# Scalar-engine layer-norm statistics: starting values and wait thresholds of the two semaphores that order the row-sum and squared-deviation passes

A Trainium2 kernel in raw Bass, reviewed for correctness before it was run.

## The reference

~~~python
import numpy as np
import jax
import jax.numpy as jnp
def _softmax(x, axis=-1):
    return jax.nn.softmax(x, axis=axis)
def _gelu(x):
    return jax.nn.gelu(x, approximate=True)
def _silu(x):
    return jax.nn.silu(x)
def _sigmoid(x):
    return jax.nn.sigmoid(x)
def _layernorm(x, axis=-1, eps=1e-5):
    m = jnp.mean(x, axis=axis, keepdims=True)
    v = jnp.var(x, axis=axis, keepdims=True)
    return (x - m) / jnp.sqrt(v + eps)
def _scatter_add(tgt, idx, src, axis=0):
    return tgt.at[idx].add(src)
def _segment_sum(src, seg, n):
    return jax.ops.segment_sum(src, seg, n)
kernel_name = 'mk_adj_resnorm_d1_adj_512_245d84'
def setup_inputs(seed: int = 0):
    np.random.seed(seed)
    _w = jnp.asarray
    def _rec_inputs():
        import jax
        import jax.numpy as jnp
        _gk = jax.random.key(seed)
        x = -0.0005963 + 1.001 * jax.random.normal(jax.random.fold_in(_gk, 1), (6144, 512), jnp.float32)
        _a = jax.random.bernoulli(jax.random.fold_in(_gk, 2), 0.00130208, (6144, 6144))
        _a = jnp.logical_or(_a, jnp.swapaxes(_a, -1, -2))
        _a = jnp.logical_or(_a, jnp.eye(6144, dtype=bool))
        adj = _a.astype(jnp.int32)
        return x, adj
    x, adj = _rec_inputs()
    def _L0_gnn_setup():
        import jax, jax.numpy as jnp
        import numpy as np
        N = 6144
        IN_F = 512
        H = 8
        DH = 64
        ALPHA = 0.2
        NEG = -1000000000.0
        key = jax.random.key(seed)
        k1, k2, k3, k4, k5 = jax.random.split(key, 5)
        x = jax.random.normal(k1, (N, IN_F), dtype=jnp.float32)
        adj = jax.random.randint(k2, (N, N), 0, 2, dtype=jnp.int32)
        W = jax.random.normal(k3, (H * DH, IN_F), dtype=jnp.float32) * (2.0 / (IN_F + H * DH)) ** 0.5
        b = jnp.zeros((H * DH,), dtype=jnp.float32)
        aw = jax.random.normal(k4, (H, DH, 2), dtype=jnp.float32) * (2.0 / (DH + 2)) ** 0.5
        return {'x': x, 'adj': adj, 'W': W, 'b': b, 'aw': aw}
    _L0_gnn_all = _L0_gnn_setup()
    _L0_gnn_in = {k: v for k, v in _L0_gnn_all.items() if k in ('W', 'b', 'aw', )}
    del _L0_gnn_all
    return {
        "x": x,
        "adj": adj,
        "L0_gnn_W": _L0_gnn_in["W"],
        "L0_gnn_b": _L0_gnn_in["b"],
        "L0_gnn_aw": _L0_gnn_in["aw"],
    }
def reference(x, adj, L0_gnn_W, L0_gnn_b, L0_gnn_aw):
    import jax
    import jax.numpy as jnp
    def _L0_gnn_ref(x, adj, W, b, aw):
        import jax, jax.numpy as jnp
        import numpy as np
        N = 6144
        IN_F = 512
        H = 8
        DH = 64
        ALPHA = 0.2
        NEG = -1000000000.0
        h = (x @ W.T + b).reshape(N, H, DH).transpose(1, 0, 2)
        a = jnp.einsum('hnd,hdk->hnk', h, aw)
        scores = jax.nn.leaky_relu(a[:, :, 0][:, :, None] + a[:, :, 1][:, None, :], ALPHA)
        mask = (adj > 0)[None, :, :]
        scores = jnp.where(mask, scores, NEG)
        p = jax.nn.softmax(scores, axis=2)
        p = jnp.where(mask, p, 0.0)
        out = jnp.einsum('hij,hjd->hid', p, h)
        out = out.transpose(1, 0, 2).reshape(N, H * DH)
        return out
    x = _layernorm(x + _L0_gnn_ref(x, adj, L0_gnn_W, L0_gnn_b, L0_gnn_aw), axis=-1)
    return x
_drawn_inputs = setup_inputs
def setup_inputs(seed=0):
    import zlib
    import numpy as np
    out = dict(_drawn_inputs(seed))
    spreads = {'L0_gnn_b': (0.0, 0.1)}
    factors = {}
    for name, (base, spread) in spreads.items():
        noise = np.random.default_rng([zlib.crc32(name.encode()), seed]).standard_normal(out[name].shape)
        drawn = base * np.exp(spread * noise) if base else spread * noise
        out[name] = jnp.asarray(drawn.astype(out[name].dtype))
    for name, factor in factors.items():
        out[name] = (out[name] * factor).astype(out[name].dtype)
    return out
~~~

## The kernel before

This version passed the check below.

~~~python
from contextlib import ExitStack
import concourse.bass as bass
from concourse import mybir
N, F_IN, HEADS, DH = 6144, 512, 8, 64
F_OUT = HEADS * DH
P = 128
TILES = N // P
KB = F_IN // P
CHUNK = 1024
CHUNKS = N // CHUNK
CT = CHUNK // P
COL = DH + 1
PAIR = 2 * COL
PER_BANK = 512 // PAIR
BANKS = -(-CT // PER_BANK)
GROUP = 8
GROUPS = TILES // GROUP
POOL_FIRST, POOL_REST = (7,), (3, 7)
DVE_FIRST = tuple(k for k in range(GROUP) if k not in POOL_FIRST)
DVE_REST = tuple(k for k in range(GROUP) if k not in POOL_REST)
POOL_FRAME = len(POOL_FIRST) + (GROUPS - 1) * len(POOL_REST)
DVE_FRAME = TILES - POOL_FRAME
MASKS_AT = ((0,), (1,), (2,), (3, 4), (5, 6), (7,))
HALF_STEP = 100.0
RAW = 2
ALPHA, EPS = 0.2, 1e-5
WORD_SCALE = 2.0 ** 22
PART_SCALE = 2.0 ** 14
LEAST_REST = 4 * 2.0 ** -24
TINY = 1e-30
def slot_count(i, slot, slots):
    return (i - slot) * (16 // slots) + 16
def mask_at(masks, g, k):
    at_k, which = (POOL_REST, 1) if k in POOL_REST else (DVE_REST, 0)
    return at(masks[which], g * len(at_k) + at_k.index(k), slice(None))
def made_before(g, at_first, at_rest, k):
    if isinstance(g, int) and g == 0:
        return at_first.index(k)
    return (g - 1) * len(at_rest) + (len(at_first) + at_rest.index(k))
def at(tensor, *index):
    keys = tuple(bass.ds(i, 1) if not isinstance(i, slice) else i for i in index)
    names = "abcdef"[:len(index)]
    ap = tensor[(slice(None),) + keys]
    return ap.rearrange(f"p {' '.join(names)} -> p ({' '.join(names)})")
def mask_pair(sb, name):
    return (sb(f"mask_bytes_{name}", [P, GROUPS * len(DVE_REST), CHUNK], mybir.dt.uint8),
            sb(f"mask_bf16_{name}", [P, GROUPS * len(POOL_REST), CHUNK], mybir.dt.bfloat16))
def project_block(nc, ctx, t, keep):
    dt, ALU, ACT, AX = mybir.dt, mybir.AluOpType, mybir.ActivationFunctionType, mybir.AxisListType
    f32, f16 = dt.float32, dt.float16
    def sb(name, shape, d=f32):
        return ctx.enter_context(nc.sbuf_tensor(name, shape, d))
    def sem(name):
        return ctx.enter_context(nc.semaphore(name))
    w_t = sb("w_t", [P, KB, F_OUT])
    att_w = sb("att_w", [P, KB, 2 * HEADS])
    bias_col = sb("bias_col", [P, KB])
    bias_row = sb("bias_row", [P, F_OUT])
    w_a = sb("w_a", [P, KB, 2 * HEADS])
    bias_a = sb("bias_a", [1, 2 * HEADS])
    ones = sb("ones", [1, P])
    ident = sb("ident", [P, P])
    XS = 2
    x_t = sb("x_t", [P, XS, KB, P])
    h = sb("h", [P, TILES, F_OUT])
    score = sb("score", [P, TILES, 2 * HEADS])
    h_max = sb("h_max", [P, TILES])
    part_max = sb("part_max", [P, HEADS + 1])
    all_max = sb("all_max", [P, HEADS + 1])
    h_bound = sb("h_bound", [P, 1])
    h_scale = sb("h_scale", [P, 1])
    arg = sb("arg", [P, 2, TILES * HEADS])
    expo = sb("expo", [P, 2, TILES * HEADS])
    lead = sb("lead", [P, 2, TILES * HEADS])
    g = sb("g", [P, TILES, HEADS])
    g_hi = sb("g_hi", [P, TILES, HEADS], f16)
    g_lo = sb("g_lo", [P, TILES, HEADS], f16)
    s_word = sb("s_word", [P, TILES * HEADS])
    s_rows = sb("s_rows", [P, 3, P])
    y = sb("y", [P, 2, F_OUT])
    g_big = y[:, 0, 0:TILES * HEADS].rearrange("p (t h) -> p t h", t=TILES)
    OUT_T = 4
    parts = sb("parts", [P, 2, HEADS, OUT_T, PAIR], f16)
    w_n = (parts[:, :, :, :, :].rearrange("p a h t c -> p (a h t c)")[:, 0:2 * KB * F_IN].bitcast(f32)
           .rearrange("p (fb k) -> p fb k", fb=KB))
    ps_h = [ctx.enter_context(nc.psum_tensor(f"ps_h{k}", [P, F_OUT], f32)) for k in range(2)]
    ps_a = [ctx.enter_context(nc.psum_tensor(f"ps_a{k}", [P, 512], f32)) for k in range(2)]
    ps_w = ctx.enter_context(nc.psum_tensor("ps_w", [P, 512], f32))
    weights_loaded, x_loaded = sem("weights_loaded"), [sem(f"x_loaded{k}") for k in range(XS)]
    consts_set, ident_set = sem("consts_set"), sem("ident_set")
    folded, fold_out = sem("folded"), sem("fold_out")
    projected, h_out, a_out, h_maxed = sem("projected"), sem("h_out"), sem("a_out"), sem("h_maxed")
    maxed, reduced, scale_set = sem("maxed"), sem("reduced"), sem("scale_set")
    args_set, exps_set, words_set = sem("args_set"), sem("exps_set"), sem("words_set")
    sp_waited = sem("sp_waited")
    leads_set, g_set = sem("leads_set"), sem("g_set")
    rows_turned, rows_out, rows_stored = sem("rows_turned"), sem("rows_out"), sem("rows_stored")
    y_set, hi_set, lo_set = sem("y_set"), sem("hi_set"), sem("lo_set")
    g_placed, parts_stored = sem("g_placed"), [sem(f"parts_stored{k}") for k in range(2)]
    raw0_loaded = [sem(f"raw0_loaded{k}") for k in range(RAW)]
    mask0_set, step_set = sem("mask0_set"), sem("step_set")
    x_tiles = t["x_t"].rearrange("(kb k) (t j) -> t k kb j", k=P, j=P)
    adj_tiles = t["adj_t"].rearrange("(t j) i -> t j i", j=P)
    LOADS = 5
    u_view = score[:, :, 0:HEADS]
    v_view = score[:, :, HEADS:2 * HEADS]
    with nc.Block() as block:
        @block.sync
        def _(sp):
            sp.dma_start(w_t[:, :, :], t["w_t"].rearrange("(kb k) f -> k kb f", k=P)).then_inc(weights_loaded, 16)
            sp.dma_start(w_n[:, :, :], t["w_n"].rearrange("(fb f) k -> f fb k", f=P)).then_inc(weights_loaded, 16)
            sp.dma_start(bias_col[:, :], t["b_col"]).then_inc(weights_loaded, 16)
            sp.dma_start(bias_row[:, :], t["b"].broadcast_to([P, F_OUT])).then_inc(weights_loaded, 16)
            sp.dma_start(att_w[:, :, :], t["att_w"].rearrange("(fb f) c -> f fb c", f=P)).then_inc(weights_loaded, 16)
            for k in range(XS):
                sp.dma_start(x_t[:, k, :, :], x_tiles[k]).then_inc(x_loaded[k], 16)
            with sp.Fori(1, TILES // XS) as n:
                for k in range(XS):
                    sp.wait_ge(projected, n * XS + (k + 1 - XS))
                    sp.dma_start(x_t[:, k, :, :], x_tiles[bass.ds(n * XS + k, 1)].rearrange("o k kb j -> (o k) kb j")
                                 ).then_inc(x_loaded[k], 16)
            sp.wait_ge(rows_out, 1)
            sp.dma_start(t["s_rows"].rearrange("(a r) j -> r a j", r=P), s_rows[:, :, :]).then_inc(rows_stored, 16)
            with sp.Fori(0, TILES // OUT_T // 2) as n:
                for k in range(2):
                    sp.wait_ge(lo_set, (n * 2 + k + 1) * OUT_T)
                    sp.sem_inc(sp_waited, 1)
                    sp.wait_ge(hi_set, (n * 2 + k + 1) * OUT_T)
                    sp.sem_inc(sp_waited, 1)
                    sp.wait_ge(g_placed, n * 4 + 2 * k + 2)
                    sp.sem_inc(sp_waited, 1)
                    sp.dma_start(
                        t["values"][:, :, bass.ds((n * 2 + k) * OUT_T, OUT_T), :].rearrange("h p t c -> p h (t c)"),
                        parts[:, k, :, :, :].rearrange("p h t c -> p h (t c)")).then_inc(parts_stored[k], 16)
            sp.wait_ge(rows_stored, 16)
            for k in range(2):
                sp.wait_ge(parts_stored[k], 16 * TILES // OUT_T // 2)
        @block.gpsimd
        def _(pool):
            nc.gpsimd.memset(keep["step"][:, :], -HALF_STEP).then_inc(step_set, 1)
            nc.gpsimd.memset(ones[:, :], 1.0).then_inc(consts_set, 1)
            nc.gpsimd.memset(ident[:, :], 0.0).then_inc(consts_set, 1)
            pool.wait_ge(consts_set, 2)
            nc.gpsimd.affine_select(out=ident[:, :], in_=ident[:, :], compare_op=ALU.not_equal, fill=1.0,
                                    base=0, pattern=[[-1, P]], channel_multiplier=1).then_inc(ident_set, 1)
            pool.wait_ge(maxed, 2)
            nc.gpsimd.partition_all_reduce(all_max[:, :], part_max[:, :], P, bass.bass_isa.ReduceOp.max
                                           ).then_inc(reduced, 1)
            pool.wait_ge(g_set, 3)
            def place(n, k):
                tiles = bass.ds((n * 2 + k) * OUT_T, OUT_T)
                for col, src in ((DH, g_hi), (COL + DH, g_lo)):
                    nc.gpsimd.tensor_copy(parts[:, k, :, :, col], src[:, tiles, :].rearrange("p t h -> p h t")
                                          ).then_inc(g_placed, 1)
            for k in range(2):
                place(0, k)
            with pool.Fori(1, TILES // OUT_T // 2) as n:
                for k in range(2):
                    pool.wait_ge(parts_stored[k], n * 16)
                    place(n, k)
        @block.scalar
        def _(act):
            act.wait_ge(folded, 1)
            nc.scalar.activation(w_a[:, :, :], ps_w[:, 0:KB * 2 * HEADS].rearrange("p (a c) -> p a c", a=KB),
                                 ACT.Copy).then_inc(fold_out, 1)
            nc.scalar.activation(bias_a[:, :], ps_w[0:1, 256:256 + 2 * HEADS], ACT.Copy).then_inc(fold_out, 1)
            def load_raw(i, k):
                act.dma_start(keep["raw"][:, k, :], adj_tiles[bass.ds(i, 1), :, 0:CHUNK].rearrange("o j i -> (o j) i")
                              ).then_inc(raw0_loaded[k], 16)
            def make_masks(g, reload):
                for k in range(GROUP):
                    i = g * GROUP + k
                    act.wait_ge(raw0_loaded[k % RAW], slot_count(i, k % RAW, RAW))
                    nc.scalar.activation(mask_at(keep["mask"][0], g, k), keep["raw"][:, k % RAW, :], ACT.Sigmoid,
                                         bias=keep["step"][:, 0:1], scale=2 * HALF_STEP).then_inc(mask0_set, 1)
                    if reload or k + RAW < GROUP:
                        act.wait_ge(mask0_set, i + 1)
                        load_raw(i + RAW, k % RAW)
            act.wait_ge(step_set, 1)
            for k in range(RAW):
                load_raw(k, k)
            with act.Fori(0, GROUPS - 1) as n:
                make_masks(n, True)
            make_masks(GROUPS - 1, False)
            act.wait_ge(args_set, 2)
            nc.scalar.activation(expo[:, 0, :], arg[:, 0, :], ACT.Exp, scale=ALPHA - 1.0).then_inc(exps_set, 1)
            nc.scalar.activation(expo[:, 1, :].rearrange("p (h t) -> p h t", h=HEADS),
                                 arg[:, 1, :].rearrange("p (t h) -> p h t", h=HEADS), ACT.Exp,
                                 scale=1.0 - ALPHA).then_inc(exps_set, 1)
            nc.scalar.activation(g[:, :, :], arg[:, 1, :].rearrange("p (t h) -> p t h", h=HEADS), ACT.Exp,
                                 scale=ALPHA).then_inc(exps_set, 1)
            act.wait_ge(rows_turned, 1)
            nc.scalar.activation(s_rows[:, :, :], ps_w[:, 0:3 * P].rearrange("p (a j) -> p a j", a=3), ACT.Copy
                                 ).then_inc(rows_out, 1)
            def leading(n, k, kk):
                i = n * 2 * OUT_T + k * OUT_T + kk
                act.wait_ge(y_set, i + 1)
                nc.scalar.activation(parts[:, k, :, kk, 0:DH], y[:, kk % 2, :].rearrange("p (h d) -> p h d", h=HEADS),
                                     ACT.Copy).then_inc(hi_set, 1)
            for k in range(2):
                for kk in range(OUT_T):
                    leading(0, k, kk)
            with act.Fori(1, TILES // OUT_T // 2) as n:
                for k in range(2):
                    act.wait_ge(parts_stored[k], n * 16)
                    for kk in range(OUT_T):
                        leading(n, k, kk)
        @block.vector
        def _(dve):
            def take(i, k):
                dve.wait_ge(projected, i + 1)
                nc.vector.tensor_tensor(at(h, i, slice(None)), ps_h[k][:, :], bias_row[:, :], ALU.add).then_inc(h_out, 1)
                nc.vector.tensor_copy(at(score, i, slice(None)), ps_a[k][:, 0:2 * HEADS]).then_inc(a_out, 1)
                dve.wait_ge(h_out, i + 1)
                nc.vector.tensor_reduce(h_max[:, bass.ds(i, 1)], at(h, i, slice(None)), AX.X, ALU.max,
                                        apply_absolute_value=True).then_inc(h_maxed, 1)
            dve.wait_ge(weights_loaded, 16 * LOADS)
            with dve.Fori(0, TILES // 2) as n:
                for k in range(2):
                    take(n * 2 + k, k)
            dve.wait_ge(a_out, TILES)
            dve.wait_ge(h_maxed, TILES)
            nc.vector.tensor_reduce(part_max[:, 0:HEADS], v_view.rearrange("p t h -> p h t"), AX.X, ALU.max
                                    ).then_inc(maxed, 1)
            nc.vector.tensor_reduce(part_max[:, HEADS:HEADS + 1], h_max[:, :], AX.X, ALU.max).then_inc(maxed, 1)
            dve.wait_ge(reduced, 1)
            v_max = all_max[:, 0:HEADS]
            nc.vector.tensor_tensor(lead[:, 0, :].rearrange("p (c h t) -> p c t h", c=CHUNKS, h=HEADS),
                                    u_view.rearrange("p (c t) h -> p c t h", c=CHUNKS),
                                    v_max.unsqueeze(1).unsqueeze(1).broadcast_to([P, CHUNKS, CT, HEADS]), ALU.add
                                    ).then_inc(scale_set, 1)
            nc.vector.tensor_tensor(arg[:, 1, :].rearrange("p (t h) -> p t h", h=HEADS), v_view,
                                    v_max.unsqueeze(1).broadcast_to([P, TILES, HEADS]), ALU.subtract).then_inc(args_set, 1)
            nc.vector.tensor_scalar(h_bound[:, :], all_max[:, HEADS:HEADS + 1], TINY, None, ALU.max).then_inc(scale_set, 1)
            dve.wait_ge(scale_set, 2)
            nc.vector.tensor_scalar(arg[:, 0, :], lead[:, 0, :], 0.0, None, ALU.max).then_inc(args_set, 1)
            nc.vector.reciprocal(keep["inv_bound"][:, :], h_bound[:, :]).then_inc(scale_set, 1)
            dve.wait_ge(scale_set, 3)
            nc.vector.tensor_scalar(h_scale[:, :], keep["inv_bound"][:, :], PART_SCALE, None, ALU.mult).then_inc(scale_set, 1)
            dve.wait_ge(exps_set, 3)
            words = (s_word, keep["r_word"])
            for a in range(2):
                nc.vector.tensor_scalar(arg[:, a, :], expo[:, a, :], WORD_SCALE, None, ALU.mult).then_inc(words_set, 1)
            nc.vector.tensor_scalar(g_big, g[:, :, :], PART_SCALE, None, ALU.mult).then_inc(g_set, 1)
            dve.wait_ge(words_set, 2)
            HALF = -65536
            for a in range(2):
                for out in (lead[:, a, :], words[a][:, :]):
                    nc.vector.tensor_scalar(out.bitcast(dt.int32), arg[:, a, :].bitcast(dt.int32), HALF, None,
                                            ALU.bitwise_and).then_inc(leads_set, 1)
            dve.wait_ge(g_set, 1)
            nc.vector.tensor_copy(g_hi[:, :, :], g_big).then_inc(g_set, 1)
            dve.wait_ge(leads_set, 4)
            for a in range(2):
                nc.vector.tensor_tensor(expo[:, a, :], arg[:, a, :], lead[:, a, :], ALU.subtract).then_inc(words_set, 1)
            dve.wait_ge(words_set, 4)
            for a in range(2):
                low = words[a][:, :].bitcast(f16).rearrange("p (n two) -> p n two", two=2)[:, :, 0]
                nc.vector.tensor_scalar(low, expo[:, a, :], LEAST_REST, None, ALU.max).then_inc(words_set, 1)
            dve.wait_ge(words_set, 6)
            nc.vector.tensor_scalar(keep["neg_r_word"][:, :], keep["r_word"][:, :], -1.0, None, ALU.mult
                                    ).then_inc(words_set, 1)
            dve.wait_ge(g_set, 2)
            nc.vector.tensor_tensor(g_lo[:, :, :], g_big, g_hi[:, :, :], ALU.subtract).then_inc(g_set, 1)
            dve.wait_ge(scale_set, 4)
            dve.wait_ge(g_set, 3)
            def value(i, k):
                nc.vector.scalar_tensor_tensor(
                    out=y[:, k % 2, :].rearrange("p (h d) -> p h d", h=HEADS),
                    in0=at(h, i, slice(None)).rearrange("p (h d) -> p h d", h=HEADS), scalar=h_scale[:, 0:1],
                    in1=at(g, i, slice(None)).unsqueeze(2).broadcast_to([P, HEADS, DH]),
                    op0=ALU.mult, op1=ALU.mult).then_inc(y_set, 1)
            def remainder(i, k, kk):
                dve.wait_ge(hi_set, i + 1)
                nc.vector.tensor_tensor(parts[:, k, :, kk, COL:COL + DH],
                                        y[:, kk % 2, :].rearrange("p (h d) -> p h d", h=HEADS),
                                        parts[:, k, :, kk, 0:DH], ALU.subtract).then_inc(lo_set, 1)
            def split(n, k):
                base = (n * 2 + k) * OUT_T
                for kk in range(OUT_T + 1):
                    if kk < OUT_T:
                        if kk >= 2:
                            dve.wait_ge(lo_set, base + kk - 1)
                        value(base + kk, kk)
                    if kk:
                        remainder(base + kk - 1, k, kk - 1)
                dve.wait_ge(lo_set, base + OUT_T)
            for k in range(2):
                split(0, k)
            with dve.Fori(1, TILES // OUT_T // 2) as n:
                for k in range(2):
                    split(n, k)
        @block.tensor
        def _(pe):
            pe.wait_ge(weights_loaded, 16 * LOADS)
            pe.wait_ge(consts_set, 2)
            for kb in range(KB):
                for fb in range(KB):
                    nc.tensor.matmul(ps_w[:, kb * 2 * HEADS:(kb + 1) * 2 * HEADS], w_n[:, fb, kb * P:(kb + 1) * P],
                                     att_w[:, fb, :], start=fb == 0, stop=fb == KB - 1)
            for fb in range(KB):
                last = nc.tensor.matmul(ps_w[0:1, 256:256 + 2 * HEADS], bias_col[:, fb:fb + 1], att_w[:, fb, :],
                                        start=fb == 0, stop=fb == KB - 1)
            last.then_inc(folded, 1)
            pe.wait_ge(fold_out, 2)
            def project(i, k, used):
                pe.wait_ge(x_loaded[k], slot_count(i, k, XS))
                if used:
                    pe.wait_ge(h_out, i - 1)
                    pe.wait_ge(a_out, i - 1)
                for kb in range(KB):
                    nc.tensor.matmul(ps_h[k % 2][:, :], x_t[:, k, kb, :], w_t[:, kb, :], start=kb == 0, stop=kb == KB - 1)
                for kb in range(KB):
                    nc.tensor.matmul(ps_a[k % 2][:, 0:2 * HEADS], x_t[:, k, kb, :], w_a[:, kb, :], start=kb == 0, stop=False)
                nc.tensor.matmul(ps_a[k % 2][:, 0:2 * HEADS], ones[:, :], bias_a[:, :], start=False, stop=True
                                 ).then_inc(projected, 1)
            for k in range(XS):
                project(k, k, k >= 2)
            with pe.Fori(1, TILES // XS) as n:
                for k in range(XS):
                    project(n * XS + k, k, True)
            pe.wait_ge(words_set, 6)
            pe.wait_ge(ident_set, 1)
            for a in range(3):
                last = nc.tensor.transpose(ps_w[:, a * P:(a + 1) * P], s_word[:, a * P:(a + 1) * P], ident[:, :])
            last.then_inc(rows_turned, 1)
def attend_block(nc, ctx, t, keep):
    dt, ALU, ACT = mybir.dt, mybir.AluOpType, mybir.ActivationFunctionType
    f32, f16, bf16 = dt.float32, dt.float16, dt.bfloat16
    def sb(name, shape, d=f32):
        return ctx.enter_context(nc.sbuf_tensor(name, shape, d))
    def sem(name):
        return ctx.enter_context(nc.semaphore(name))
    mask = (keep["mask"][0], mask_pair(sb, "odd"))
    raw, step, r_word, neg_r_word = keep["raw"], keep["step"], keep["r_word"], keep["neg_r_word"]
    s_sb = sb("s_sb", [P, 2, CHUNK])
    word = sb("word", [P, GROUP, CHUNK])
    vals = sb("vals", [P, 2, TILES, PAIR], f16)
    sums = sb("sums", [P, CT, PAIR])
    num = sums[:, :, 0:COL]
    head_out = sums[:, :, 0:DH]
    den = sb("den", [P, CT])
    inv = sb("inv", [P, CT])
    res = sb("res", [P, CT, F_OUT])
    total = sb("total", [P, CT])
    neg_mean = sb("neg_mean", [P, CT])
    square = sb("square", [P, CT])
    std = sb("std", [P, CT])
    rstd = sb("rstd", [P, CT])
    shift = sb("shift", [P, CT])
    eps = sb("eps", [P, 1])
    s_ps = [ctx.enter_context(nc.psum_tensor(f"s_ps{k}", [P, CHUNK], f32)) for k in range(2)]
    junk = ctx.enter_context(nc.psum_tensor("junk", [P, F_OUT], f32))
    acc = [ctx.enter_context(nc.psum_tensor(f"acc{k}", [P, 512], f32)) for k in range(BANKS)]
    def halves(k):
        return (word[:, k, :].bitcast(bf16).rearrange("p (n two) -> p n two", two=2)[:, :, 1],
                word[:, k, :].bitcast(f16).rearrange("p (n two) -> p n two", two=2)[:, :, 0])
    slots_freed = sem("slots_freed")
    dve_words = sem("dve_words")
    excess_set = sem("excess_set")
    maxed = sem("maxed")
    pool_words = sem("pool_words")
    s_loaded = [sem(f"s_loaded{k}") for k in range(2)]
    s_placed = sem("s_placed")
    vals_loaded = [sem(f"vals_loaded{k}") for k in range(2)]
    raw_loaded = [sem(f"raw_loaded{k}") for k in range(RAW)]
    masks_made = sem("masks_made")
    sums_out = sem("sums_out")
    summed = sem("summed")
    dens_set = sem("dens_set")
    invs_set = sem("invs_set")
    heads_out = sem("heads_out")
    heads_added = sem("heads_added")
    res_loaded = sem("res_loaded")
    eps_set = sem("eps_set")
    sp_waited, pool_waited = sem("sp_waited2"), sem("pool_waited")
    totals_set, means_set = sem("totals_set"), sem("means_set")
    squares_set, stds_set = sem("squares_set"), sem("stds_set")
    rstds_set, shifts_set = sem("rstds_set"), sem("shifts_set")
    normed = sem("normed")
    stored = sem("stored")
    adj_tiles = t["adj_t"].rearrange("(t j) i -> t j i", j=P)
    s_frames = t["s_rows"].rearrange("(f t) j -> f (t j)", t=CT)
    x_chunks = t["x"].rearrange("(c t i) f -> c i t f", t=CT, i=P)
    out_chunks = t["out"].rearrange("(c t i) f -> c i t f", t=CT, i=P)
    frames = CHUNKS * HEADS
    def over_frames(engine, frame, first_head_done, chunk_done):
        def chunk(c, odd, first, last):
            frame(c, 0, c * HEADS, odd, 0, follows=not first, masks=False, last=False)
            first_head_done(c, not first)
            with engine.Fori(0, (HEADS - 2) // 2) as n:
                for k in range(2):
                    frame(c, n * 2 + (k + 1), c * HEADS + n * 2 + (k + 1), odd, 1 - k, follows=True,
                          masks=not last, last=False)
            frame(c, HEADS - 1, c * HEADS + HEADS - 1, odd, 1, follows=True, masks=False, last=last)
        chunk(0, 0, True, False)
        with engine.Fori(0, (CHUNKS - 2) // 2) as m:
            for k in range(2):
                chunk(m * 2 + (k + 1), 1 - k, False, False)
        chunk(CHUNKS - 1, 1, False, True)
        chunk_done()
    with nc.Block() as block:
        @block.sync
        def _(sp):
            def load_frame(f, head, slot):
                sp.dma_start(s_sb[:, slot, :], s_frames[bass.ds(f, 1), :].broadcast_to([P, CHUNK])).then_inc(s_loaded[slot], 16)
                sp.dma_start(vals[:, slot, :, :], t["values"][bass.ds(head, 1)].rearrange("o p t c -> (o p) t c")
                             ).then_inc(vals_loaded[slot], 16)
            def frame(c, h, f, odd, h_odd, follows, masks, last):
                if not last:
                    sp.wait_ge(pool_words, f * POOL_FRAME + 1)
                    sp.sem_inc(sp_waited, 1)
                    sp.wait_ge(s_placed, f + 1)
                    sp.sem_inc(sp_waited, 1)
                    sp.wait_ge(slots_freed, f * TILES + GROUP)
                    sp.sem_inc(sp_waited, 1)
                    after = 0 if isinstance(h, int) and h == HEADS - 1 else h + 1
                    load_frame(f + 1, after, 1 - h_odd)
                for k in range(GROUP if masks else 0):
                    j = (h - 1) * GROUP + k
                    sp.wait_ge(masks_made, c * TILES + j + 1)
                    sp.dma_start(raw[:, k % RAW, :],
                                 adj_tiles[bass.ds(j, 1), :, bass.ds((c + 1) * CHUNK, CHUNK)]
                                 .rearrange("o j i -> (o j) i")).then_inc(raw_loaded[k % RAW], 16)
            def store(c):
                sp.wait_ge(normed, (c + 1) * CT)
                sp.dma_start(out_chunks[bass.ds(c, 1)].rearrange("o i t f -> (o i) t f"), res[:, :, :]).then_inc(stored, 16)
            def first_head_done(c, follows):
                if follows:
                    store(c - 1)
                    sp.wait_ge(stored, c * 16)
                sp.dma_start(res[:, :, :], x_chunks[bass.ds(c, 1)].rearrange("o i t f -> (o i) t f")).then_inc(res_loaded, 16)
            load_frame(0, 0, 0)
            over_frames(sp, frame, first_head_done, lambda: store(CHUNKS - 1))
            sp.wait_ge(stored, CHUNKS * 16)
        @block.scalar
        def _(act):
            act.sem_inc(s_placed, 1)
            act.sem_inc(masks_made, RAW)
            act.sem_inc(sums_out, BANKS)
            act.sem_inc(heads_out, 1)
            def place(f, slot):
                act.wait_ge(s_loaded[slot], slot_count(f, slot, 2))
                nc.scalar.activation(s_ps[slot][:, :], s_sb[:, slot, :], ACT.Copy).then_inc(s_placed, 1)
            def make_mask(c, h, odd, k):
                act.wait_ge(raw_loaded[k % RAW], slot_count(c * TILES + (h - 1) * GROUP + k, k % RAW, RAW))
                nc.scalar.activation(mask_at(mask[1 - odd], h - 1, k), raw[:, k % RAW, :], ACT.Sigmoid,
                                     bias=step[:, 0:1], scale=2 * HALF_STEP).then_inc(masks_made, 1)
            def unmasked(f, h, h_odd, g, k):
                n = f * POOL_FRAME + made_before(g, POOL_FIRST, POOL_REST, k)
                at_r = bass.ds(h * TILES + g * GROUP + k, 1)
                act.wait_ge(slots_freed, f * TILES + g * GROUP + (k + 1))
                nc.scalar.activation(word[:, k, :], s_sb[:, h_odd, :], ACT.Relu, bias=neg_r_word[:, at_r]
                                     ).then_inc(excess_set, 1)
                act.wait_ge(excess_set, n + 1)
                nc.scalar.activation(word[:, k, :], word[:, k, :], ACT.Identity, bias=r_word[:, at_r]).then_inc(maxed, 1)
            def scale(f):
                act.wait_ge(invs_set, f + 1)
                act.wait_ge(summed, f + 1)
                for k in range(CT):
                    last = nc.scalar.activation(head_out[:, k, :], num[:, k, 0:DH], ACT.Copy, scale=inv[:, k:k + 1])
                last.then_inc(heads_out, 1)
            def norm_stats(c):
                act.wait_ge(heads_added, (c + 1) * HEADS + 1)
                for k in range(CT):
                    act.wait_ge(totals_set, c * CT + k) if not (isinstance(c, int) and c * CT + k == 0) else None
                    nc.scalar.activation(junk[:, :], res[:, k, :], ACT.Identity, accum_out=total[:, k:k + 1]
                                         ).then_inc(totals_set, 1)
                act.wait_ge(totals_set, c * CT + CT)
                nc.scalar.mul(neg_mean[:, :], total[:, :], -1.0 / F_OUT).then_inc(means_set, 1)
                act.wait_ge(means_set, c + 1)
                for k in range(CT):
                    act.wait_ge(squares_set, c * CT + k) if not (isinstance(c, int) and c * CT + k == 0) else None
                    nc.scalar.activation(junk[:, :], res[:, k, :], ACT.Square, bias=neg_mean[:, k:k + 1],
                                         accum_out=square[:, k:k + 1]).then_inc(squares_set, 1)
                act.wait_ge(squares_set, c * CT + CT)
                nc.scalar.activation(std[:, :], square[:, :], ACT.Sqrt, bias=eps[:, 0:1], scale=1.0 / F_OUT
                                     ).then_inc(stds_set, 1)
            def norm_out(c):
                act.wait_ge(rstds_set, c + 1)
                act.wait_ge(shifts_set, c + 1)
                for k in range(CT):
                    nc.scalar.activation(res[:, k, :], res[:, k, :], ACT.Identity, bias=shift[:, k:k + 1],
                                         scale=rstd[:, k:k + 1]).then_inc(normed, 1)
            def frame(c, h, f, odd, h_odd, follows, masks, last):
                first_head = isinstance(h, int) and h == 0
                act.wait_ge(s_loaded[h_odd], slot_count(f, h_odd, 2))
                for g in range(GROUPS):
                    for k in (POOL_REST if g else POOL_FIRST):
                        unmasked(f, h, h_odd, g, k)
                    if g == 0 and not last:
                        act.wait_ge(dve_words, f * DVE_FRAME + 1)
                        place(f + 1, 1 - h_odd)
                    if g == 0 and masks:
                        act.wait_ge(pool_words, f * POOL_FRAME + 1)
                    if g == 1 and follows:
                        scale(f - 1)
                    if g == 3 and first_head and follows:
                        norm_stats(c - 1)
                    for k in MASKS_AT[g] if masks else ():
                        make_mask(c, h, odd, k)
                act.wait_ge(slots_freed, (f + 1) * TILES + GROUP)
                act.wait_ge(heads_added, f + 1)
                for b in range(BANKS):
                    n = min(PER_BANK, CT - b * PER_BANK)
                    nc.scalar.activation(sums[:, b * PER_BANK:b * PER_BANK + n, :],
                                         acc[b][:, 0:n * PAIR].rearrange("p (t c) -> p t c", t=n), ACT.Copy
                                         ).then_inc(sums_out, 1)
            def first_head_done(c, follows):
                if follows:
                    norm_out(c - 1)
            def chunk_done():
                scale(frames - 1)
                norm_stats(CHUNKS - 1)
                norm_out(CHUNKS - 1)
            act.wait_ge(eps_set, 1)
            place(0, 0)
            over_frames(act, frame, first_head_done, chunk_done)
        @block.vector
        def _(dve):
            dve.sem_inc(dve_words, 1)
            def words(f, h, odd, h_odd, g, ks):
                for k in ks:
                    dve.wait_ge(slots_freed, f * TILES + g * GROUP + (k + 1))
                    nc.vector.scalar_tensor_tensor(
                        out=word[:, k, :], in0=s_ps[h_odd][:, :],
                        scalar=r_word[:, bass.ds(h * TILES + g * GROUP + k, 1)],
                        in1=mask_at(mask[odd], g, k), op0=ALU.max, op1=ALU.mult).then_inc(dve_words, 1)
            def invert(f):
                dve.wait_ge(dens_set, f + 1)
                dve.wait_ge(heads_out, f + 1)
                nc.vector.reciprocal(inv[:, :], den[:, :]).then_inc(invs_set, 1)
            def invert_std(c):
                dve.wait_ge(stds_set, c + 1)
                nc.vector.reciprocal(rstd[:, :], std[:, :]).then_inc(rstds_set, 1)
            def frame(c, h, f, odd, h_odd, follows, masks, last):
                first_head = isinstance(h, int) and h == 0
                if first_head:
                    dve.wait_ge(masks_made, c * TILES + RAW)
                dve.wait_ge(s_placed, f + 2)
                words(f, h, odd, h_odd, 0, DVE_FIRST)
                words(f, h, odd, h_odd, 1, DVE_REST)
                if follows:
                    invert(f - 1)
                with dve.Fori(2, GROUPS - 1) as g:
                    words(f, h, odd, h_odd, g, DVE_REST)
                words(f, h, odd, h_odd, GROUPS - 1, DVE_REST[:4])
                if first_head and follows:
                    invert_std(c - 1)
                words(f, h, odd, h_odd, GROUPS - 1, DVE_REST[4:])
            def chunk_done():
                invert(frames - 1)
                invert_std(CHUNKS - 1)
            over_frames(dve, frame, lambda c, follows: None, chunk_done)
        @block.gpsimd
        def _(pool):
            pool.sem_inc(pool_words, 1)
            pool.sem_inc(heads_added, 1)
            nc.gpsimd.memset(eps[:, :], EPS).then_inc(eps_set, 1)
            def words(f, odd, g):
                for k in (POOL_FIRST if isinstance(g, int) and g == 0 else POOL_REST):
                    n = f * POOL_FRAME + made_before(g, POOL_FIRST, POOL_REST, k)
                    pool.wait_ge(maxed, n + 1)
                    nc.gpsimd.tensor_tensor(word[:, k, :], word[:, k, :], mask_at(mask[odd], g, k), ALU.mult).then_inc(pool_words, 1)
            def add_parts(f):
                pool.wait_ge(sums_out, (f + 2) * BANKS)
                nc.gpsimd.tensor_tensor(num, sums[:, :, 0:COL], sums[:, :, COL:PAIR], ALU.add).then_inc(summed, 1)
                pool.wait_ge(summed, f + 1)
                pool.sem_inc(pool_waited, 1)
                nc.gpsimd.tensor_scalar(den[:, :], num[:, :, DH], TINY, keep["inv_bound"][:, 0:1], ALU.max, ALU.mult
                                        ).then_inc(dens_set, 1)
            def add_head(f, c, h):
                pool.wait_ge(heads_out, f + 2)
                pool.wait_ge(res_loaded, c * 16 + 16)
                cols = res[:, :, bass.ds(h * DH, DH)]
                nc.gpsimd.tensor_tensor(cols, cols, head_out[:, :, :], ALU.add).then_inc(heads_added, 1)
            def shifts(c):
                pool.wait_ge(rstds_set, c + 1)
                pool.wait_ge(means_set, c + 1)
                nc.gpsimd.tensor_tensor(shift[:, :], neg_mean[:, :], rstd[:, :], ALU.mult).then_inc(shifts_set, 1)
            def frame(c, h, f, odd, h_odd, follows, masks, last):
                first_head = isinstance(h, int) and h == 0
                if follows:
                    add_parts(f - 1)
                if first_head:
                    pool.wait_ge(masks_made, c * TILES + RAW)
                words(f, odd, 0)
                words(f, odd, 1)
                if follows:
                    if first_head:
                        add_head(f - 1, c - 1, HEADS - 1)
                    else:
                        add_head(f - 1, c, h - 1)
                with pool.Fori(2, GROUPS) as g:
                    words(f, odd, g)
            def first_head_done(c, follows):
                if follows:
                    shifts(c - 1)
            def chunk_done():
                add_parts(frames - 1)
                add_head(frames - 1, CHUNKS - 1, HEADS - 1)
                shifts(CHUNKS - 1)
            over_frames(pool, frame, first_head_done, chunk_done)
        @block.tensor
        def _(pe):
            pe.sem_inc(slots_freed, GROUP)
            def tile(f, h_odd, g, k, made_by, n, first):
                pe.wait_ge(made_by, n)
                hi, lo = halves(k)
                v = at(vals, h_odd, g * GROUP + k, slice(None))
                for i in range(CT):
                    b, a = i // PER_BANK, i % PER_BANK
                    if first and a == 0:
                        pe.wait_ge(sums_out, f * BANKS + (b + 1))
                    out = acc[b][:, a * PAIR:(a + 1) * PAIR]
                    nc.tensor.matmul(out, hi[:, i * P:(i + 1) * P], v, start=first and a == 0, stop=False,
                                     skip_group_check=True)
                    last = nc.tensor.matmul(out, lo[:, i * P:(i + 1) * P], v, start=False, stop=True, skip_group_check=True)
                last.then_inc(slots_freed, 1)
            def head(f, h_odd):
                pe.wait_ge(vals_loaded[h_odd], slot_count(f, h_odd, 2))
                def group(g, at_pool):
                    for k in range(GROUP):
                        first = isinstance(g, int) and g == 0 and k == 0
                        if k in at_pool:
                            n = f * POOL_FRAME + made_before(g, POOL_FIRST, POOL_REST, k)
                            tile(f, h_odd, g, k, pool_words, n + 2, first)
                        else:
                            n = f * DVE_FRAME + made_before(g, DVE_FIRST, DVE_REST, k)
                            tile(f, h_odd, g, k, dve_words, n + 2, first)
                group(0, POOL_FIRST)
                with pe.Fori(1, GROUPS) as g:
                    group(g, POOL_REST)
            with pe.Fori(0, frames // 2) as n:
                for k in range(2):
                    head(n * 2 + k, k)
def build(nc, t):
    dt = mybir.dt
    t["s_rows"] = nc.dram_tensor("s_rows_dram", (CHUNKS * HEADS * CT, P), dt.float32, kind="Internal").ap()
    t["values"] = nc.dram_tensor("values_dram", (HEADS, P, TILES, PAIR), dt.float16, kind="Internal").ap()
    with ExitStack() as ctx:
        def sb(name, shape, d):
            return ctx.enter_context(nc.sbuf_tensor(name, shape, d))
        keep = {
            "mask": (mask_pair(sb, "even"),),
            "raw": sb("raw", [P, RAW, CHUNK], dt.int32),
            "step": sb("step", [P, 1], dt.float32),
            "r_word": sb("r_word", [P, HEADS * TILES], dt.float32),
            "neg_r_word": sb("neg_r_word", [P, HEADS * TILES], dt.float32),
            "inv_bound": sb("inv_bound", [P, 1], dt.float32),
        }
        with ExitStack() as first:
            project_block(nc, first, t, keep)
        with ExitStack() as second:
            attend_block(nc, second, t, keep)
def kernel(x, adj, L0_gnn_W, L0_gnn_b, L0_gnn_aw):
    import numpy as np
    import concourse.bacc as bacc
    from concourse.bass_utils import run_bass_kernel_spmd
    x, adj, w, b, aw = (np.asarray(a) for a in (x, adj, L0_gnn_W, L0_gnn_b, L0_gnn_aw))
    att_w = np.zeros((HEADS, DH, 2, HEADS), aw.dtype)
    for head in range(HEADS):
        att_w[head, :, :, head] = aw[head]
    att_w = att_w.reshape(F_OUT, 2 * HEADS)
    arrays = {
        "x": x, "x_t": np.ascontiguousarray(x.T), "adj_t": np.ascontiguousarray(adj.T),
        "w_n": w, "w_t": np.ascontiguousarray(w.T), "b": b.reshape(1, -1), "b_col": b.reshape(KB, P).T, "att_w": att_w,
    }
    nc = bacc.Bacc("TRN2", target_bir_lowering=False, num_devices=1, dynamic_dma_scratch_size=2048)
    t = {n: nc.dram_tensor(f"{n}_dram", a.shape, mybir.dt.from_np(a.dtype), kind="ExternalInput").ap()
         for n, a in arrays.items()}
    t["out"] = nc.dram_tensor("out_dram", (N, F_OUT), mybir.dt.float32, kind="ExternalOutput").ap()
    build(nc, t)
    r = run_bass_kernel_spmd(nc, [{f"{n}_dram": np.ascontiguousarray(a) for n, a in arrays.items()}], core_ids=[0])
    return r.results[0]["out_dram"]
~~~

## The change

The layer-norm statistics run on the scalar engine as two passes of eight activations per chunk, each pass chained through its own semaphore, `totals_set` and `squares_set`. The change gives both semaphores a starting credit of one; the block already gives starting credits to `s_placed`, `masks_made`, `sums_out` and `heads_out`. Every threshold then rises by one, the special case for the very first activation goes away, and every wait asks for a value of at least one. The arithmetic and the order of the work stay as they were.

~~~diff
--- before.py
+++ after.py
@@ -438,8 +438,10 @@
             act.sem_inc(s_placed, 1)
             act.sem_inc(masks_made, RAW)
             act.sem_inc(sums_out, BANKS)
             act.sem_inc(heads_out, 1)
+            act.sem_inc(squares_set, 1)
+            act.sem_inc(totals_set, 1)
             def place(f, slot):
                 act.wait_ge(s_loaded[slot], slot_count(f, slot, 2))
                 nc.scalar.activation(s_ps[slot][:, :], s_sb[:, slot, :], ACT.Copy).then_inc(s_placed, 1)
             def make_mask(c, h, odd, k):
@@ -462,19 +464,19 @@
                 last.then_inc(heads_out, 1)
             def norm_stats(c):
                 act.wait_ge(heads_added, (c + 1) * HEADS + 1)
                 for k in range(CT):
-                    act.wait_ge(totals_set, c * CT + k) if not (isinstance(c, int) and c * CT + k == 0) else None
+                    act.wait_ge(totals_set, c * CT + (k + 1))
                     nc.scalar.activation(junk[:, :], res[:, k, :], ACT.Identity, accum_out=total[:, k:k + 1]
                                          ).then_inc(totals_set, 1)
-                act.wait_ge(totals_set, c * CT + CT)
+                act.wait_ge(totals_set, (c + 1) * CT + 1)
                 nc.scalar.mul(neg_mean[:, :], total[:, :], -1.0 / F_OUT).then_inc(means_set, 1)
                 act.wait_ge(means_set, c + 1)
                 for k in range(CT):
-                    act.wait_ge(squares_set, c * CT + k) if not (isinstance(c, int) and c * CT + k == 0) else None
+                    act.wait_ge(squares_set, c * CT + (k + 1))
                     nc.scalar.activation(junk[:, :], res[:, k, :], ACT.Square, bias=neg_mean[:, k:k + 1],
                                          accum_out=square[:, k:k + 1]).then_inc(squares_set, 1)
-                act.wait_ge(squares_set, c * CT + CT)
+                act.wait_ge(squares_set, (c + 1) * CT + 1)
                 nc.scalar.activation(std[:, :], square[:, :], ACT.Sqrt, bias=eps[:, 0:1], scale=1.0 / F_OUT
                                      ).then_inc(stds_set, 1)
             def norm_out(c):
                 act.wait_ge(rstds_set, c + 1)
~~~

## The check

The check is the build for the chip, then a run in the instruction-level simulator with its race detector on. The run must end, and the outputs must be finite and agree with the reference within bounds. The ways it can end:

A. it passes
B. a data race: two accesses to the same memory (SBUF, PSUM or DRAM) that nothing orders, a PSUM bank conflict among them
C. a semaphore race: a wait that different increments can meet, or an increment or clear that is not ordered with a wait and can change what the wait sees
D. deadlock or hang: instructions wait on each other for ever, whether the build finds the cycle, the simulator stops, or the run times out
E. NaN or inf turns up in an output or on the way
F. wrong values: finite, but they differ from the reference by more than the check allows
G. a read of memory that was never written or still holds another tile's data, or an access out of bounds
H. the build refuses the kernel: no space, an operand or instruction that the hardware rules do not allow, or a check of the builder such as low-precision accumulation
I. the chip stops the program with an error

## The review, before the run

**Who touches the two semaphores.** `totals_set` and `squares_set` appear only in the scalar engine's program: the two new `sem_inc` lines, the waits in `norm_stats`, and the `.then_inc` on its activations. No other engine waits on them. SP, Vector and Pool use `means_set`, `stds_set`, `rstds_set`, `shifts_set` and `normed`, whose counts are untouched. No outside threshold is left without the new offset.

**Counts over every trip.** CT = 8 and CHUNKS = 6.
- `norm_stats(c - 1)` runs in the first frame of chunks 1 to 5, and `chunk_done` adds `norm_stats(CHUNKS - 1)`. That is six calls, for c = 0 to 5, in order.
- Before call c, `totals_set` holds 1 + 8c. The wait before activation k is `c * CT + (k + 1)`, which is exactly 1 + 8c + k, so all k earlier activations of this call have finished.
- After the loop the value is 1 + 8(c + 1), equal to `(c + 1) * CT + 1`.
- For c = 0, k = 0 the threshold is 1, met by the credit. For c = 1, k = 0 it is 9. At the end, c = 5, it is 49.
- `squares_set` follows the same sequence.

Each threshold is the old one plus one, against a count that is also one higher. No wait is weaker and none is unreachable.

**Semaphore race.** A wait for v could be met early only if a later increment could arrive in place of an earlier one. Each activation is issued after the wait for all earlier increments, so the increments form a chain. The credit comes from the scalar engine's own sequencer, at the head of its program, before any wait on these semaphores. `wait_ge(totals_set, 1)` can be met only by it, since the first activation that increments lies behind that wait.

**Credit against semaphore reuse.** `project_block` releases its semaphores before `attend_block` takes its own. `heads_out`, `s_placed`, `masks_made` and `sums_out` already take credits at the same point on the same engine, in the version that passed. About thirty semaphores are taken in each block, so the two belong to the same population.

**Same-engine wait on a `sem_inc`.** This is the one new combination: the existing credits on ACT are waited on by other engines. The increment needs no other engine and precedes the wait in program order, so it cannot block. Same-engine waits on completion counts already exist with `excess_set`.

**Data ordered by the waits.**
- `junk` is overwritten by sixteen activations per chunk. The per-k waits order each write after the previous one, and the waits after the two loops order pass against pass and chunk against chunk.
- `total` is read by `nc.scalar.mul(neg_mean...` after `(c + 1) * CT + 1`, with all eight accumulator outputs complete.
- `square` is read by the `Sqrt` activation after the matching `squares_set` wait.
- `neg_mean` is still guarded by `act.wait_ge(means_set, c + 1)`.
- `res` is still guarded by `heads_added`, whose threshold did not change.

**Expressions.** In the rolled loop c is a register expression. `(c + 1) * CT + 1` has the form of the existing `(c + 1) * HEADS + 1`, and `c * CT + (k + 1)` differs from the old form by a constant. The deleted Python test had been false at every call: c is never the integer 0 there, because the call for c = 0 comes from chunk 1, in the rolled loop. The first trip therefore used to wait for 0, and now waits for 1.

**Unchanged.** SBUF and PSUM allocation, shapes, dtypes, DMA traffic and numerics are as in the passing version. Two sequencer increments are added and no semaphore.

**Least trusted place.** The two new `sem_inc` lines, because everything rests on the credit being counted exactly once before the first wait. They stand outside every loop and run once.

A 0.95, B 0.01, C 0.015, D 0.01, E 0.002, F 0.003, G 0.002, H 0.006, I 0.002

Forecast: A

## The result

The version passed the check.

## Which parts matter

Each of these was run through the same check:

- the change without its part at lines 442 to 442 (from `def place(f, slot):`) of the kernel before: deadlocked ("DeadlockException: Deadlock detected! / simulate(): machine quiescent with 9 timeline(s) still parked — deadlock: /   core 0 I-11230: parked on SemWait { wait: SyncWait { sync_type: semaphore, id: 162, ant_name: Some("normed"), wait_mode: sem_ge_reg, wait_value: None, wait_reg: Some("SP_tmp_1099") }, receive_overhead_ns: 0 }")
- the change without its part at lines 466 to 469 (from `act.wait_ge(totals_set, c * CT + k) if not (isinstance(c, int) and c *`) of the kernel before: failed with a data race ("RaceCondition: Single-core race (core 0) / WRITE(junk) without proper synchronization with prior op WRITE(junk) which is Activation instruction #487, but this WRITE is only synchronized with Activation instructions through #485. / Prior Instruction I-2750 : ACT Activation wait:S[totals_set]>=R[Activation_tmp_2747] out=[dt.float32@junk_set:[[512, 128], [1, 512]], dt.float32@total_set:[[8, 128], [1, 1]]] in=[dt.float32@res_set:[[4096, 128], [1, 512]], 0, 1, 0] func=ActivationFunctionType.Identity  update:S[totals_set]++1")
- the change without its part at lines 473 to 476 (from `act.wait_ge(squares_set, c * CT + k) if not (isinstance(c, int) and c `) of the kernel before: failed with a data race ("RaceCondition: Single-core race (core 0) / WRITE(junk) without proper synchronization with prior op WRITE(junk) which is Activation instruction #496, but this WRITE is only synchronized with Activation instructions through #495. / Prior Instruction I-2785 : ACT Activation wait:S[squares_set]>=R[Activation_tmp_2747] out=[dt.float32@junk_set:[[512, 128], [1, 512]], dt.float32@square_set:[[8, 128], [1, 1]]] in=[dt.float32@res_set:[[4096, 128], [1, 512]], dt.float32@neg_mean_set:[[8, 128], [1, 1]], 1, 0] func=ActivationFunctionType.Square  update:S[squares_s")

## Why

**What holds.** The change raises the count and the thresholds of two semaphores by the same one. `act.sem_inc(totals_set, 1)` and `act.sem_inc(squares_set, 1)` run once, outside every loop. Each activation adds one more. When call c of `norm_stats` starts, each semaphore holds 1 + 8c. The wait `act.wait_ge(totals_set, c * CT + (k + 1))` asks for 1 + 8c + k, which is the credit, all earlier calls and the k earlier activations of this call. The wait after the loop, `(c + 1) * CT + 1`, is 9 for c = 0 and 49 for c = 5, so it needs all eight activations.

**`junk`.** Every activation of both passes writes the same PSUM tensor. Within a pass, the only wait that orders activation k after activation k − 1 is the per-k wait. Two runs confirm this. Each kept the credits and put back the old waits of one pass, `c * CT + k` and `c * CT + CT`.
- The count then runs one ahead. In call c = 0 the wait for k = 1 asks for 1, which the credit alone meets, so the second write of `junk` may start while the first is in flight.
- With the `totals_set` waits put back, the run ended in `WRITE(junk) without proper synchronization with prior op WRITE(junk)`, and the prior instruction printed is an `Identity` activation. With the `squares_set` waits put back, the same race was reported, with a `Square` activation as the prior instruction.

**`total` and `square`.** The same slip would let `nc.scalar.mul(neg_mean...` start after seven of the eight accumulator outputs, because 8(c + 1) would be met by the credit, the 8c of the earlier calls and seven of this call. The `Sqrt` would stand likewise towards `square`. The two runs with old waits put back report `junk`, so this second race is counted out here, not seen.

**The first trip.** The first call comes from chunk 1, in a rolled loop, so its c is a register value of 0 and its first wait now asks for 1. Only the credit can supply that.
- In scalar-engine order, this wait stands in the first head's frame at `g == 3`. The activation that increments `totals_set` stands just after it, and `norm_out`, which raises `normed`, stands after that frame. SP's `sp.wait_ge(normed, (c + 1) * CT)` stands in `store`.
- Without the credits the scalar engine waits for a count that only its own next activation can raise, and SP waits for `normed` from further down the same program. That run deadlocked, and the printed line shows SP parked on `normed`. The scalar engine's own parked wait is not in the printed text; it follows from the count.

**Semaphore race.** The increments form a chain, because each activation is issued behind a wait for all the earlier ones. No other engine increments or waits on either semaphore. The pass agrees with this.

**What is not settled.** The two credits were removed together; removing only one is not run. The kernel before passed without credits and with lower thresholds, so the runs show that credits and thresholds must move together, not that the check needs the credits.

## On a chip

The pass leaves open the timing of real accumulator outputs. The Trainium skill's "VectorE: DVE Perf Modes" page says a ScalarE accumulator output used as the next instruction's `scale` operand was read stale on trn2 without a semaphore, so the waits after the two loops matter there as well. No run on a chip is shown.

## The review in hindsight

The forecast of A was right. The deciding step was the count in "Counts over every trip": "Before call c, `totals_set` holds 1 + 8c", set against thresholds of 1 + 8c + k and `(c + 1) * CT + 1`, with the conclusion "No wait is weaker and none is unreachable." The runs with a part left out show both sides of that sentence. Credits without raised thresholds weaken the waits and race on `junk`; raised thresholds without credits are unreachable and deadlock.

The review also put its least trust in lines that matter. It named the two `sem_inc` lines, and taking them out deadlocked the simulated run. Its remark that `wait_ge(totals_set, 1)` "can be met only by" the credit is the reason. It saw too that the deleted Python test had been false at every call, so the first trip used to wait for 0; without that, the move from 0 to 1 could have been missed.

It did not spell out what a credit with unchanged thresholds would do. That case is the most instructive one here, but leaving it out did not affect the verdict.

## What to carry to other kernels

When a semaphore gets a starting credit, list every wait on it and, where the order is to stay as it was, raise each threshold by the credit, the wait after the loop included. With a credit of one, a threshold left behind is met one completion early and can race on a scratch buffer that successive instructions write; a raised threshold without its credit is never met when every other increment that could meet it lies behind the wait. Check the first trip with real numbers, and remember that a Python test on a loop index is decided at build time and does not see a register value of 0.
